# A change to a kernel

A Trainium2 kernel in raw Bass. Each change is traced through the code before it is run; then its result is given, and at the end why.

## The inputs

From the reference program:

~~~python
kernel_name = 'mk_hybrid_d1_jaxref_r8_f1d7cb'
~~~

The reference program's inputs, by name, type and shape:

~~~text
L0_attn_a_hidden_states: float32 [1, 2048, 256]
L0_attn_a_Wq: float32 [256, 384]
L0_attn_a_Wk: float32 [256, 384]
L0_attn_a_Wv: float32 [256, 384]
L0_attn_a_Wa: float32 [256, 6]
L0_attn_a_Wb: float32 [256, 6]
L0_attn_a_Wg: float32 [256, 384]
L0_attn_a_Wo: float32 [384, 256]
L0_attn_a_conv_q: float32 [384, 4]
L0_attn_a_conv_k: float32 [384, 4]
L0_attn_a_conv_v: float32 [384, 4]
L0_attn_a_rms_w: float32 [64]
L0_attn_b_Wq: float32 [256, 256]
L0_attn_b_Wkv: float32 [256, 64]
L0_attn_b_Wk: float32 [64, 256]
L0_attn_b_Wv: float32 [64, 256]
L0_attn_b_Wo: float32 [256, 256]
L0_ffn_gate_up_proj: float32 [8, 352, 256]
L0_ffn_down_proj: float32 [8, 256, 176]
L0_ffn_router_w: float32 [8, 256]
~~~

## The kernel

This version passes the check below. Parts that the changes do not touch are left out, as marked.

~~~python
from contextlib import ExitStack
import numpy as np
import concourse.bass as bass
from concourse import mybir
P = 128
F32 = mybir.dt.float32
F32R = mybir.dt.float32r
BF16 = mybir.dt.bfloat16
I32 = mybir.dt.int32
U32 = mybir.dt.uint32
ALU = mybir.AluOpType
ACT = mybir.ActivationFunctionType
# ... lines 13 to 26 left out
HB, HD = 16, 16
LAT = 64
PERSIST = 16
WIN = PERSIST + 2 * P
HG = HB // 2
STK = 3 * HD
# ... lines 33 to 37 left out
def before(it, k=1, n=1):
    return it * n + k
def build(nc, t, out):
    ctx = ExitStack()
    with ctx:
        def sb(name, shape, dt=F32):
            return ctx.enter_context(nc.sbuf_tensor(name, shape, dt))
# ... lines 45 to 60 left out
        bank = [ctx.enter_context(nc.psum_tensor(f"bank{i}", [P, 2, CH], F32)) for i in range(4)]
# ... lines 62 to 128 left out
        with nc.Block() as block:
            @block.sync
            def _(sp):
                sp.dma_start(ident[:], t["ident"]).then_inc(consts_in, 16)
                for c in range(NCH):
                    tiles = slice(c * TPC, (c + 1) * TPC)
# ... lines 135 to 194 left out
    def sb(name, shape, dt=F32):
        return ctx.enter_context(nc.sbuf_tensor(name, shape, dt))
# ... lines 197 to 272 left out
def recurrence(nc, octx, ctx, wts, x, xn, xTh, xTl, yT, psY, bank, tl, credit, tail_stats_dve, tail_xn_dve, tail_split_dve,
               tail_pool, tail_pe, tail_act, osem, ident, minus_half, m):
    wfh, wfl, wvh, wvl, wgh, wgl, woh, wol, wabh, wabl, sel, selr, headsum, convv, rmsw, sscale = wts
    with ctx:
        def sb(name, shape, dt=F32):
            return ctx.enter_context(nc.sbuf_tensor(name, shape, dt))
# ... lines 279 to 332 left out
        with nc.Block() as block:
            @block.tensor
            def _(pe):
# ... lines 336 to 388 left out
                def squares(it):
                    for g in range(GT):
                        pe.wait_ge(sq_ready, now(it, g + 1, GT))
                        for i in range(TPC):
                            last = pe.matmul(psB[:, 0, i * HA:(i + 1) * HA], sq[:, g, i * P:(i + 1) * P],
                                             headsum[:, g // 2, 0:HA], start=g == 0 and i == 0, stop=g == GT - 1,
                                             skip_group_check=True)
# ... lines 396 to 653 left out
        def sb(name, shape, dt=F32):
            return octx.enter_context(nc.sbuf_tensor("f_" + name, shape, dt))
# ... lines 656 to 667 left out
        self.both = sb("both", [P, NE, TH], BF16)
# ... lines 669 to 729 left out
def uses(n, i, ring):
    return (n - 1 - i) // ring + 1 if n > i else 0
def pe_logits(pe, m, xTh, xTl, h, dst):
    for i in range(NTH):
        cols = slice((h * NTH + i) * P, (h * NTH + i + 1) * P)
        for k in range(KD):
            pe.matmul(dst[:, i * 2 * NE:(i + 1) * 2 * NE], xTh[:, k, cols], m.wr[:, k].rearrange("p a e -> p (a e)"),
                      start=k == 0, stop=True, skip_group_check=True)
            mm = pe.matmul(dst[:, i * 2 * NE:i * 2 * NE + NE], xTl[:, k, cols], m.wr[:, k, 0],
                           start=False, stop=True, skip_group_check=True)
# ... lines 740 to 745 left out
class Routing:
# ... lines 747 to 818 left out
    def shares(self):
        dve, m, h = self.dve, self.m, self.h
        mine = slice(h * NTH, (h + 1) * NTH)
# ... lines 822 to 875 left out
        mm = pe.transpose(psZ[:, k * P:(k + 1) * P], xn[:, c, k * P:(k + 1) * P], ident[:])
# ... lines 877 to 897 left out
        def sb(name, shape, dt=F32):
            return ctx.enter_context(nc.sbuf_tensor(f"f{turn + 1}_{name}", shape, dt))
# ... lines 900 to 1173 left out
    return {
        "wgu": gup.transpose(2, 0, 1).reshape(D, NE * 2 * FH),
        "wd": np.concatenate([np.asarray(a["L0_ffn_down_proj"]).transpose(2, 0, 1),
                              np.zeros((FH, NE, 2 * FH - D), np.float32)], 2).reshape(FH, NE * 2 * FH),
        "wr": np.asarray(a["L0_ffn_router_w"]).T,
        "lower": lower,
        "tri": np.triu(np.ones((P, P), np.float32), 1),
        "tile": np.arange(SLOT_TILES, dtype=np.float32).reshape(1, -1),
    }
class AttentionConstants:
    names = ("bkv", "bq", "bk", "bv", "bo")
    def __init__(self, nc, ctx, t, osem):
        def sb(name, shape, dt=F32):
            return ctx.enter_context(nc.sbuf_tensor("b_" + name, shape, dt))
        def sem(name):
            return osem("b_" + name)
        shapes = {"bkv": [P, KD, LAT], "bq": [P, KD, D], "bk": [LAT, D], "bv": [LAT, D], "bo": [P, KD, D]}
        self.src = t
        self.wh = {n: sb(n + "h", shapes[n], F32R) for n in self.names}
        self.wl = {n: sb(n + "l", shapes[n], F32R) for n in self.names}
        self.maskf = sb("maskf", [P, 2, P])
        self.maskT = sb("maskT", [P, 2, P], BF16)
        self.eye = sb("eye", [P, P], BF16)
        self.eye8 = sb("eye8", [P, HB // 2, PERSIST], BF16)
        self.later = sb("later", [P, P], I32)
        self.QS, self.KS = sb("QS", [P, HB // 2, 6 * P], F32R), sb("KS", [P, HB // 2, 6 * P], F32R)
        self.w_in = {n: sem("in_" + n) for n in self.names}
        self.mask_in, self.wh_done, self.wl_done = sem("mask_in"), sem("wh"), sem("wl")
        self.q_pads, self.k_pads, self.masks_done = sem("q_pads"), sem("k_pads"), sem("masks")
    def raw_in(self, flat):
        self.raw = {"bkv": flat[:, 0:128].rearrange("p (k c) -> p k c", k=KD),
                    "bq": flat[:, 128:640].rearrange("p (k c) -> p k c", k=KD),
                    "bk": flat[0:LAT, 640:896], "bv": flat[0:LAT, 896:1152],
                    "bo": flat[:, 128:640].rearrange("p (k c) -> p k c", k=KD)}
    def load(self, sp):
        for n in self.names[:-1]:
            src = self.src[n].rearrange("(k p) m -> p k m", p=P) if n in ("bq", "bkv") else self.src[n]
            sp.dma_start(self.raw[n], src).then_inc(self.w_in[n], 16)
        sp.dma_start(self.maskf[:], self.src["bmask"]).then_inc(self.mask_in, 16)
        sp.dma_start(self.later[:], self.src["blater"]).then_inc(self.mask_in, 16)
    def load_last(self, sp):
        sp.wait_ge(self.wl_done, 2)
        sp.dma_start(self.raw["bo"], self.src["bo"].rearrange("(k p) m -> p k m", p=P)).then_inc(self.w_in["bo"], 16)
    def weight_high(self, act, i):
        n = self.names[i]
        act.wait_ge(self.w_in[n], 16)
        act.activation(self.wh[n][:], self.raw[n], ACT.Copy).then_inc(self.wh_done, 1)
    def weight_low(self, dve, i):
        n = self.names[i]
        dve.wait_ge(self.wh_done, i + 1)
        dve.tensor_tensor(self.wl[n][:], self.raw[n], self.wh[n][:].bitcast(F32), ALU.subtract).then_inc(self.wl_done, 1)
    def constants(self, dve, ident):
        dve.wait_ge(self.mask_in, 32)
        dve.tensor_copy(self.maskT[:], self.maskf[:]).then_inc(self.masks_done, 1)
        dve.tensor_copy(self.eye[:], ident[:]).then_inc(self.masks_done, 1)
        dve.tensor_copy(self.eye8[:], ident[:, 0:PERSIST].unsqueeze(1).broadcast_to([P, HB // 2, PERSIST])).then_inc(self.masks_done, 1)
    def pads(self, pool):
        for rows in (slice(32, 64), slice(96, 128)):
            pool.memset(self.KS[rows].bitcast(F32), 1.0).then_inc(self.k_pads, 1)
        for rows in (slice(32, 64), slice(96, 128)):
            pool.memset(self.QS[rows].bitcast(F32), 0.0).then_inc(self.q_pads, 1)
        pool.wait_ge(self.k_pads, 2)
        pool.wait_ge(self.q_pads, 2)
def attention(nc, at, routing, back, x, xn, xTh, xTl, stats, meanvar, vareps, rstd, minus_half, bank, sem, ident):
    NB = T // P
    NHC = NB // 2
    RING = 6
    SLOTS = HB // 2
    NQUAD = SLOTS // 2
    HV1 = HD + 1
    CG = 32
    SCALE = HD ** -0.5
    LEAD = 2
    ctx = ExitStack()
    with ctx:
        def sb(name, shape, dt=F32):
            return ctx.enter_context(nc.sbuf_tensor("b_" + name, shape, dt))
        wh, wl, maskT, eye, eye8, later, QS, KS = at.wh, at.wl, at.maskT, at.eye, at.eye8, at.later, at.QS, at.KS
        wl_done, masks_done, q_pads, k_pads = at.wl_done, at.masks_done, at.q_pads, at.k_pads
        lath, latl = sb("lath", [LAT, 2 * P], F32R), sb("latl", [LAT, 2 * P], F32R)
# ... lines 1254 to 1260 stand in the diff
        prob = sb("prob", [P, 2, 2, 2 * 2 * P])
        pp = sb("pp", [P, 2 * P])
        m = sb("m", [P, 2, SLOTS])
        mp = sb("mp", [P, 2, SLOTS])
        nm = sb("nm", [P, 2, HB])
        nmT = sb("nmT", [HB, 2, P], F32R)
        rinv = sb("rinv", [P, HB])
        on = sb("on", [P, D])
        oTh, oTl = sb("oTh", [P, KD, P], F32R), sb("oTl", [P, KD, P], F32R)
        psS, psT = bank[0], bank[1]
        psO, psJ = bank[2][:, 0], bank[2][:, 1]
        psY, psX = bank[3][:, 0], bank[3][:, 1]
        own_s = psS[:].rearrange("p h (i w k) -> p h i w k", i=2, w=2)
        own_t = psT[:].rearrange("p h (i w k) -> p h i w k", i=2, w=2)
        o_heads = psX.rearrange("p (h s) -> p h s", s=CG)
        v_ones, kp_zero, vp_zero = sem("b_v_ones"), sem("b_kp_zero"), sem("b_vp_zero")
        kp_done, vp_in = sem("b_kp"), sem("b_vp_in")
        lat_ready, lath_done, latl_done = sem("b_lat"), sem("b_lath"), sem("b_latl")
        q_ready, qh_done, ql_done = sem("b_q"), sem("b_qh"), sem("b_ql")
        k_ready, kh_done, kl_done = sem("b_k"), sem("b_kh"), sem("b_kl")
        v_ready, v_done = sem("b_v"), sem("b_vdone")
        q_in, k_in = [sem("b_q_in0"), sem("b_q_in1")], [sem("b_k_in0"), sem("b_k_in1")]
        s_ready, sel_done, m_done = sem("b_s"), sem("b_sel"), sem("b_m")
        sp_ready, sp_done, nm_done = sem("b_sp"), sem("b_spdone"), sem("b_nm")
        mt_ready, nmt_done, nm_in = sem("b_mt"), sem("b_nmt"), [sem("b_nm_in0"), sem("b_nm_in1")]
        t_ready, e_done, kept = sem("b_t"), sem("b_e"), sem("b_kept")
        tp_ready, ep_done = sem("b_tp"), sem("b_ep")
        pp_zero, vp_done, pv_done, ot_done, o_ready = sem("b_pp_zero"), sem("b_vp"), sem("b_pv"), sem("b_ot"), sem("b_o")
        ri_done, on_done = sem("b_ri"), sem("b_on")
        oT_ready, oh_done, ol_done = sem("b_oT"), sem("b_oh"), sem("b_ol")
        y_ready, x_new = sem("b_y"), sem("b_x")
        st_done, mv_done = sem("b_st"), sem("b_mv")
        ve_done, rstd_done = sem("b_ve"), sem("b_rstd")
        xn_done, xT_ready, xh_done, xl_done = sem("b_xn"), sem("b_xT"), sem("b_xh"), sem("b_xl")
        def quad(n, u):
            return NQUAD * n + u
        def halves(n):
            return 96 * (n // 2 + 1)
        def ring(n):
            return slice((n % RING) * P, (n % RING + 1) * P)
        def ring2(hc):
            return slice((2 * hc % RING) * P, (2 * hc % RING + 2) * P)
        def xblk(b):
            return x[:, b * D:(b + 1) * D]
        NSTEP = NQUAD + 1
        PERIODS = NB + 4
        ROUTED_AT = NTH + LEAD + 2
        SEND = {}
        for i in range(NTH):
            for c in range(2):
                period, place = divmod(2 * i + c, 3)
                SEND.setdefault((ROUTED_AT + 2 + period, (0, 0, 2)[place]), []).append((i, c))
        PROJ = {}
        for hc in range(1, NHC):
            PROJ[2 * hc - 2, 0] = ("lat", hc)
            PROJ[2 * hc - 2, 2] = ("q", hc)
            PROJ[2 * hc - 2, 4] = ("k", hc)
            PROJ[2 * hc - 1, 2] = ("v", hc)
        def step_of(s):
            return s // NSTEP, s % NSTEP
        UNIT = {step_of(2 + i): NTH + i for i in range(NTH)}
        UNIT_NORM = {step_of(3 + i): NTH + i for i in range(NTH)}
        UNIT_TURNED = {step_of(4 + i): NTH + i for i in range(NTH)}
        UNIT_LOW = {step_of(5 + i): NTH + i for i in range(NTH)}
        with nc.Block() as block:
            @block.sync
            def _(sp):
                def stack_q(hc):
                    sp.wait_ge(ql_done, hc + 1)
                    if hc == 0:
                        sp.wait_ge(q_pads, 2)
                    if hc >= 3:
                        sp.wait_ge(t_ready, quad(2 * hc - 5, NQUAD))
                    for half in range(2):
                        for blk, src in enumerate((qh, ql, qh)):
                            rows = slice(64 * half + HD * blk, 64 * half + HD * blk + HD)
                            sp.dma_start(QS[rows, :, ring2(hc)].bitcast(F32),
                                         src[64 * half:64 * half + 64].bitcast(F32)).then_inc(q_in[hc % 2], 16)
                def stack_k(hc):
                    sp.wait_ge(kl_done, hc + 1)
                    if hc == 0:
                        sp.wait_ge(k_pads, 2)
                    if hc >= 3:
                        sp.wait_ge(t_ready, quad(2 * hc - 4, NQUAD))
                    for half in range(2):
                        for blk, src in enumerate((kh, kh, kl)):
                            rows = slice(64 * half + HD * blk, 64 * half + HD * blk + HD)
                            sp.dma_start(KS[rows, :, ring2(hc)].bitcast(F32),
                                         src[64 * half:64 * half + 64].bitcast(F32)).then_inc(k_in[hc % 2], 16)
                def max_rows(n):
                    sp.wait_ge(nmt_done, n + 1)
                    for half in range(2):
                        row = 64 * half + 3 * HD
                        sp.dma_start(QS[row:row + 1, :, ring(n)].bitcast(F32),
                                     nmT[half * SLOTS:(half + 1) * SLOTS, n % 2].bitcast(F32)).then_inc(nm_in[n % 2], 16)
                stack_q(0)
                stack_k(0)
                sp.wait_ge(v_done, 1)
                sp.wait_ge(vp_zero, 1)
                for i in range(HB // 2):
                    c = i % 4 * CG
                    sp.dma_start(VP[i * PERSIST:(i + 1) * PERSIST, i // 4:NQUAD:2, c:c + HV1],
                                 V[0:PERSIST, 0].rearrange("p (g i) d -> p g i d", g=2)[:, :, i]).then_inc(vp_in, 16)
                for n in range(PERIODS):
                    if 0 <= n - 1 < NB:
                        max_rows(n - 1)
                    hc = n // 2 + 1
                    if hc < NHC and n % 2 == 0:
                        stack_q(hc)
                        stack_k(hc)
            @block.gpsimd
            def _(pool):
                pool.memset(V[:], 1.0).then_inc(v_ones, 1)
# ... lines 1374 to 1380 stand in the diff
                    pool.wait_ge(routing.got[c % GB], 32 * (c // GB + 1))
                for half in range(2):
# ... lines 1383 to 1394 stand in the diff
                        pool.wait_ge(routing.xn_done, NU)
                    pool.tensor_scalar(vareps[:, 0:1], meanvar[:, 0, 1:2], EPS, None, ALU.add).then_inc(ve_done, 1)
                    pool.wait_ge(ve_done, b + 1)
                    pool.wait_ge(xn_done, b)
                    pool.tensor_tensor(rstd[:, 0:1], vareps[:, 0:1], minus_half[:, 0:1], ALU.pow).then_inc(rstd_done, 1)
                def keep(b, u):
                    pool.wait_ge(e_done, quad(b, u + 1))
                    halves_of = prob[:, quad(b, u) % 2].rearrange("p h (i w k) -> p (h i) w k", i=2, w=2)
                    if b > 0:
                        pool.affine_select(halves_of[:, :, 0], halves_of[:, :, 0], [[0, 4], [-1, P]], ALU.is_gt, 0.0,
                                           base=0, channel_multiplier=1)
                    pool.affine_select(halves_of[:, :, 1], halves_of[:, :, 1], [[0, 4], [1, P]], ALU.is_ge, 0.0,
                                       base=0, channel_multiplier=-1).then_inc(kept, 1)
                for n in range(PERIODS):
                    b = n - LEAD
                    for u in range(NSTEP):
                        if 0 <= b < NB and u >= 1:
                            keep(b, u - 1)
                        for i, c in SEND.get((n, u), ()):
                            pool_scatter(pool, routing, xn, 1, 0, i, c)
                        if u == 1 and 0 <= n - 4 < NB:
                            rstd_of(n - 4)
                        if (n, u) in UNIT:
                            c = UNIT[n, u]
                            if c + GB - 1 < NU:
                                pool_gather(pool, routing, back, 0, c + GB - 1)
                            pool_deviation(pool, routing, vareps, meanvar, rstd, minus_half, c)
            @block.tensor
            def _(pe):
                def project(dst, name, c0, c1, hc):
                    n = 0
                    for k in range(KD):
                        for w, xx in ((wh, xTh), (wl, xTh), (wh, xTl)):
                            mm = pe.matmul(dst, w[name][:, k, c0:c1], xx[:, k, hc * 2 * P:(hc + 1) * 2 * P],
                                           start=n == 0, stop=n == 3 * KD - 1)
                            n += 1
                    return mm
                def task(what, hc):
                    if what == "lat":
                        if hc == 0:
                            pe.wait_ge(wl_done, 1)
                        else:
                            pe.wait_ge(v_done, hc)
                        if 2 * hc - 2 >= 5:
                            pe.wait_ge(xl_done, 2 * hc - 6)
                        if hc == NHC // 2:
                            pe.wait_ge(routing.xl_done, NU)
                        project(psJ[0:LAT, 0:2 * P], "bkv", 0, LAT, hc).then_inc(lat_ready, 1)
                    elif what == "q":
                        if hc == 0:
                            pe.wait_ge(wl_done, 2)
                        pe.wait_ge(latl_done, hc + 1)
                        if hc >= 2:
                            pe.wait_ge(nmt_done, 2 * hc - 2)
                        for g in range(KD):
                            mm = project(psJ[:, g * 2 * P:(g + 1) * 2 * P], "bq", g * P, (g + 1) * P, hc)
                        mm.then_inc(q_ready, 1)
                    elif what == "k":
                        if hc == 0:
                            pe.wait_ge(wl_done, 3)
                        pe.wait_ge(ql_done, hc + 1)
                        if 2 * hc - 2 >= 4:
                            pe.wait_ge(xl_done, 2 * hc - 5)
                        for g in range(KD):
                            for n, (w, z) in enumerate(((wh, lath), (wl, lath), (wh, latl))):
                                mm = pe.matmul(psJ[:, g * 2 * P:(g + 1) * 2 * P], w["bk"][:, g * P:(g + 1) * P], z[:],
                                               start=n == 0, stop=n == 2)
                        mm.then_inc(k_ready, 1)
                    else:
                        if hc == 0:
                            pe.wait_ge(wl_done, 4)
                        pe.wait_ge(kl_done, hc + 1)
                        if hc >= 1:
                            pe.wait_ge(nmt_done, 2 * hc - 1)
                        for j in range(2):
                            for n, (w, z) in enumerate(((wh, lath), (wl, lath), (wh, latl))):
                                mm = pe.matmul(psJ[:, j * D:(j + 1) * D], z[:, j * P:(j + 1) * P], w["bv"][:],
                                               start=n == 0, stop=n == 2)
                        mm.then_inc(v_ready, 1)
                def scores(n, u):
                    if u == 0:
                        if n % 2 == 0:
                            pe.wait_ge(q_in[n // 2 % 2], halves(n // 2))
                            pe.wait_ge(k_in[n // 2 % 2], halves(n // 2))
                        if n >= 2:
                            pe.wait_ge(sp_done, n - 1)
                    if n + u > 0:
                        pe.wait_ge(m_done, quad(n, u))
                    if n == 0:
                        for half in range(2):
                            for i in range(2):
                                pe.matmul(own_s[:, half, i, 1], maskT[:, 1], eye[:], start=i == 0, stop=False,
                                          skip_group_check=True)
                    for i in range(2):
                        for half in range(2):
                            rows = slice(64 * half, 64 * half + STK)
                            q = QS[rows, 2 * u + i, ring(n)]
                            if n == 0:
                                mm = pe.matmul(own_s[:, half, i, 1], q, KS[rows, 2 * u + i, ring(n)],
                                               start=False, stop=True, skip_group_check=True)
                            elif n % RING == 0:
                                pe.matmul(own_s[:, half, i, 0], q, KS[rows, 2 * u + i, ring(n - 1)],
                                          start=True, stop=True)
                                mm = pe.matmul(own_s[:, half, i, 1], q, KS[rows, 2 * u + i, ring(n)],
                                               start=True, stop=True)
                            else:
                                both = slice(ring(n - 1).start, ring(n).stop)
                                mm = pe.matmul(psS[:, half, 2 * i * P:2 * (i + 1) * P], q, KS[rows, 2 * u + i, both],
                                               start=True, stop=True)
                    mm.then_inc(s_ready, 1)
# ... lines 1505 to 1511 stand in the diff
                        mm = pe.matmul(psS[:, 0, s * 2 * PERSIST:(s + 1) * 2 * PERSIST], QS[:, s, ring(n)],
                                       KP[:, s], start=n > 1, stop=True, skip_group_check=True)
                    mm.then_inc(sp_ready, 1)
                def transposed(b, u):
                    if u == 0:
                        if b == 0:
                            pe.wait_ge(nm_in[0], 32)
                        else:
                            pe.wait_ge(ep_done, b)
                    else:
                        pe.wait_ge(e_done, quad(b, u))
                    for i in range(2):
                        for w in range(2):
                            if b == 0 and w == 0:
                                continue
                            for half in range(2):
                                rows = slice(64 * half, 64 * half + 64)
                                mm = pe.matmul(own_t[:, half, i, w], KS[rows, 2 * u + i, ring(b - 1 + w)],
                                               QS[rows, 2 * u + i, ring(b)], start=True, stop=True)
                    mm.then_inc(t_ready, 1)
                def transposed_persist(b):
                    pe.wait_ge(nm_in[b % 2], 32 * (b // 2 + 1))
                    pe.wait_ge(e_done, quad(b, 0))
                    if b == 1:
                        for g in range(2):
# ... lines 1537 to 1545 stand in the diff
                        pe.wait_ge(pp_zero, 1)
                        pe.wait_ge(vp_in, 16 * HB // 2)
                    else:
# ... lines 1549 to 1557 stand in the diff
                        pe.wait_ge(v_done, b // 2 + 1)
                    pe.wait_ge(kept, quad(b, u + 1))
                    for w in range(2):
                        if b == 0 and w == 0:
                            continue
                        for i in range(2):
                            for half in range(2):
                                j = 2 * i + half
                                c = (2 * i + w) * P
                                mm = pe.matmul(psO[CG * j:CG * j + HV1, u * P:(u + 1) * P], V[:, (b - 1 + w) % RING, 4 * u + j],
                                               prob[:, quad(b, u) % 2, half, c:c + P],
                                               start=False, stop=True, skip_group_check=True)
                    mm.then_inc(pv_done, 1)
                def values_back(b):
                    pe.wait_ge(ot_done, b + 1)
                    if b == 0:
                        pe.wait_ge(routing.xl_done, NU)
                    else:
                        pe.wait_ge(on_done, b)
                    for u in range(NQUAD):
                        mm = pe.transpose(psX[:, u * P:(u + 1) * P], OT[:, u * P:(u + 1) * P], ident[:])
                    mm.then_inc(o_ready, 1)
                def max_transposed(n):
                    pe.wait_ge(nm_done, n + 1)
                    if n % 2 == 1 and n // 2 + 2 <= NHC - 1:
                        pe.wait_ge(latl_done, n // 2 + 3)
                    elif n % 2 == 0 and n // 2 + 1 <= NHC - 1:
                        pe.wait_ge(kl_done, n // 2 + 2)
                    elif n >= 4:
                        pe.wait_ge(xl_done, n - 3)
                    pe.transpose(psJ[0:HB, 0:P], nm[:, n % 2], ident[:]).then_inc(mt_ready, 1)
                def out_transposed(b):
                    pe.wait_ge(on_done, b + 1)
                    if b > 0:
                        pe.wait_ge(x_new, b)
                    for k in range(KD):
                        mm = pe.transpose(psY[:, k * P:(k + 1) * P], on[:, k * P:(k + 1) * P], ident[:])
                    mm.then_inc(oT_ready, 1)
                def project_out(b):
                    pe.wait_ge(ol_done, b + 1)
                    if b == 0:
                        pe.wait_ge(wl_done, 5)
                    n = 0
                    for k in range(KD):
                        for oo, w in ((oTh, wh), (oTl, wh), (oTh, wl)):
                            mm = pe.matmul(psY[:, D:2 * D], oo[:, k], w["bo"][:, k], start=n == 0, stop=n == 3 * KD - 1)
                            n += 1
                    mm.then_inc(y_ready, 1)
                def tail_transposed(b):
                    pe.wait_ge(xn_done, b + 1)
                    hc = (b + 4) // 2 + 1 if b % 2 == 0 else (b + 5) // 2
                    if hc < NHC:
                        pe.wait_ge(ql_done if b % 2 == 0 else v_done, hc + 1)
                    else:
                        pe.wait_ge(nmt_done, min(b + 4, NB))
                    for k in range(KD):
                        mm = pe.transpose(psJ[:, k * P:(k + 1) * P], xn[:, b, k * P:(k + 1) * P], ident[:])
                    mm.then_inc(xT_ready, 1)
                for what in ("lat", "q", "k", "v"):
                    task(what, 0)
                pe.wait_ge(masks_done, 3)
                for n in range(PERIODS):
                    b = n - LEAD
                    for u in range(NSTEP):
                        if n < NB:
                            if u < NQUAD:
                                scores(n, u)
                            elif n >= 1:
                                scores_persist(n)
                        if 0 <= b < NB:
                            if (n, u) == (ROUTED_AT, 1):
                                pe.wait_ge(routing.route, routed(1, 0, TAKEN))
                            if (n, u) == (ROUTED_AT + 1, 1):
                                pe.wait_ge(routing.route, routed(1, 0, COPIED))
                            if u > 0:
                                transposed(b, u - 1)
                            elif b >= 1:
                                transposed_persist(b)
                            if (n, u) == (ROUTED_AT, 0):
                                pe.wait_ge(xl_done, NTH)
                                pe_logits(pe, routing, xTh, xTl, 0, psT[:, 1])
                            if (n, u) == (ROUTED_AT + 1, 0):
                                pe_ranks(pe, routing, 1, 0, psT[:, 1])
# ... lines 1641 to 1644 left out
                        if u == 0 and 0 <= b - 1 < NB:
                            values(b - 1, NQUAD - 1)
# ... lines 1647 to 1664 left out
            def _(act):
                def task(what, hc):
# ... lines 1667 to 1681 left out
                    else:
# ... lines 1683 to 1685 left out
                        if hc >= 3:
                            act.wait_ge(pv_done, quad(2 * hc - 4, NQUAD))
# ... lines 1688 to 1690 left out
                def expo(b, u):
# ... lines 1692 to 1698 left out
                    else:
                        ins = act.activation(dst, psT[:], ACT.Exp, scale=SCALE)
                    ins.then_inc(e_done, 1)
                def expo_persist(b):
                    act.wait_ge(tp_ready, b)
                    act.wait_ge(vp_done, b)
                    act.activation(pp[:], psT[:, 0, 0:2 * P], ACT.Exp, scale=SCALE).then_inc(ep_done, 1)
                def values_out(b):
                    act.wait_ge(pv_done, quad(b, NQUAD))
                    if b > 0:
                        act.wait_ge(o_ready, b)
                    act.activation(OT[:], psO, ACT.Copy).then_inc(ot_done, 1)
# ... lines 1711 to 1749 left out
            def _(dve):
# ... lines 1751 to 1770 left out
                def maxima_persist(n):
                    if n >= 2:
                        dve.wait_ge(mt_ready, n - 1)
                    if n == 0:
                        dve.wait_ge(m_done, quad(0, NQUAD))
# ... lines 1776 to 1778 left out
                    dve.tensor_reduce(mp[:].rearrange("p h s -> p s h"),
                                      psS[:, 0, 0:2 * P].rearrange("p (s h c) -> p s h c", h=2, c=PERSIST),
# ... lines 1781 to 1819 left out
                dve.memset(VP[:], 0.0).then_inc(vp_zero, 1)
                dve.memset(pp[:], 0.0).then_inc(pp_zero, 1)
                first = Routing(dve, routing, 1, 0)
                for n in range(PERIODS):
                    b = n - LEAD
                    for u in range(NSTEP):
                        if n < NB:
                            if u < NQUAD:
# ... lines 1828 to 1832 left out
                        if (n, u) == (ROUTED_AT, 0):
                            first.take(psT[:, 1])
# ... lines 1835 to 1838 left out
                        if (n, u) == (ROUTED_AT + 1, 0):
                            first.take_counts(psT[:, 1])
# ... lines 1841 to 1867 left out
def attention_inputs(a):
# ... lines 1869 to 1872 left out
    heads = [g_ * 8 + half * 4 + j for j in range(4) for g_ in range(2) for half in range(2)]
# ... lines 1874 to 1888 left out
~~~

## The check

Each version is built for the chip and then run in the instruction-level simulator with its race detector on. The run must end, and the outputs must be finite and agree with the reference within bounds. A version can fail by a data race, a semaphore race, a deadlock, NaN or inf, wrong values, a read of memory that it has not written, or a refusal by the build. The simulator fills memory that was never written with NaN and refuses most reads of bytes that still belong to an earlier tile.

## Change 1, to the kernel above

~~~diff
--- before.py
+++ after.py
@@ -1254,7 +1254,7 @@
         qh, ql = sb("qh", [P, KD, 2 * P], F32R), sb("ql", [P, KD, 2 * P], F32R)
         kh, kl = sb("kh", [P, KD, 2 * P], F32R), sb("kl", [P, KD, 2 * P], F32R)
         KP = sb("KP", [P, SLOTS, 2 * PERSIST], F32R)
-        KPT = sb("KPT", [P, SLOTS, P], F32R)
+        KPT = sb("KPT", [P, SLOTS, 2 * PERSIST])
         V = sb("V", [P, RING, HB, HV1])
         VP = sb("VP", [P, NQUAD, 4 * CG])
         OT = sb("OT", [P, NQUAD * P])
@@ -1374,7 +1374,7 @@
                 for c in range(NTH, NTH + GB - 1):
                     pool_gather(pool, routing, back, 0, c)
                 pool.memset(KP[:].bitcast(F32), 0.0).then_inc(kp_zero, 1)
-                pool.memset(KPT[:].bitcast(F32), 0.0).then_inc(kp_zero, 1)
+                pool.memset(KPT[:], 0.0).then_inc(kp_zero, 1)
                 pool.wait_ge(k_in[0], 96)
                 pool.wait_ge(kp_zero, 2)
                 for c in range(NTH, NTH + GB - 1):
@@ -1383,12 +1383,9 @@
                     r = 64 * half
                     pool.tensor_copy(KP[r:r + STK, :, half * PERSIST:(half + 1) * PERSIST],
                                      KS[r:r + STK, :, 0:PERSIST]).then_inc(kp_done, 1)
-                    for i in range(NQUAD):
-                        c = (2 * i + half) * PERSIST
-                        pool.tensor_copy(KPT[r:r + STK + 1].rearrange("p (g i) c -> p g i c", g=2)[:, :, i, c:c + PERSIST],
-                                         KS[r:r + STK + 1].rearrange("p (g i) c -> p g i c", g=2)[:, :, i, 0:PERSIST])\
-                            .then_inc(kp_done, 1)
-                pool.wait_ge(kp_done, 2 * (NQUAD + 1))
+                    pool.tensor_copy(KPT[r:r + STK + 1, :, half * PERSIST:(half + 1) * PERSIST],
+                                     KS[r:r + STK + 1, :, 0:PERSIST].bitcast(F32)).then_inc(kp_done, 1)
+                pool.wait_ge(kp_done, 4)
                 def rstd_of(b):
                     pool.wait_ge(mv_done, b + 1)
                     if b == 0:
@@ -1505,7 +1502,7 @@
                 def scores_persist(n):
                     pe.wait_ge(m_done, quad(n, NQUAD))
                     if n == 1:
-                        pe.wait_ge(kp_done, 2 * (NQUAD + 1))
+                        pe.wait_ge(kp_done, 4)
                         pe.matmul(psS[:, 0, 0:2 * P], maskT[:, 1],
                                   eye[:, 0:PERSIST].unsqueeze(1).broadcast_to([P, HB, PERSIST]), start=True, stop=True)
                     for s in range(SLOTS):
@@ -1537,9 +1534,9 @@
                             pe.matmul(psT[:, 0, g * P:(g + 1) * P], eye8[:].rearrange("p i c -> p (i c)"), maskT[:, 1],
                                       start=g == 0, stop=True, skip_group_check=True)
                     for s in range(SLOTS):
-                        g = s // NQUAD
-                        mm = pe.matmul(psT[:, 0, g * P:(g + 1) * P], KPT[:, s], QS[:, s, ring(b)],
-                                       start=b > 1 and s % NQUAD == 0, stop=s % NQUAD == NQUAD - 1, skip_group_check=True)
+                        g, i = divmod(s, NQUAD)
+                        mm = pe.matmul(psT[CG * i:CG * (i + 1), 0, g * P:(g + 1) * P], KPT[:, s], QS[:, s, ring(b)].bitcast(F32),
+                                       start=b > 1, stop=True, skip_group_check=True)
                     mm.then_inc(tp_ready, 1)
                 def values_persist(b):
                     if b == 0:
@@ -1549,9 +1546,9 @@
                         pe.wait_ge(ep_done, b)
                         pe.wait_ge(ot_done, b)
                     for u in range(NQUAD):
-                        g = u // 2
-                        mm = pe.matmul(psO[:, u * P:(u + 1) * P], VP[:, u], pp[:, g * P:(g + 1) * P],
-                                       start=u == 0, stop=True, skip_group_check=True)
+                        g, rows = u // 2, slice(64 * (u % 2), 64 * (u % 2) + 64)
+                        mm = pe.matmul(psO[:, u * P:(u + 1) * P], VP[rows, u], pp[rows, g * P:(g + 1) * P],
+                                       start=True, stop=True, skip_group_check=True)
                     mm.then_inc(vp_done, 1)
                 def values(b, u):
                     if u == 0 and b % 2 == 0:
~~~

### Trace

1. The hunks, in order.
- `KPT` goes from `[P, SLOTS, P]` F32R to `[P, SLOTS, 2 * PERSIST]` F32, which is 8 × 32 words per partition.
- The `KPT` memset loses its bitcast. `kp_zero` is unchanged.
- Four `KPT` copies per half become one. The `kp_done` wait on Pool goes from 10 to 4.
- The PE wait on `kp_done` in `scores_persist` goes from 10 to 4.
- `transposed_persist` writes `psT[CG * i:CG * (i + 1), 0, ...]` from a 32-column `KPT[:, s]` and an F32 view of `QS`, with `start=b > 1`.
- `values_persist` contracts over 64 rows, `VP[rows, u]` and `pp[rows, ...]`, with `start=True` on all four matmuls into `psO`.

2. Constants. `HB` = 16, `SLOTS` = 8, `NQUAD` = 4, `STK` = 48, `CG` = 32, `HV1` = 17. `OT` is `[P, NQUAD * P]` and is copied whole from `psO`, so `psO = bank[2][:, 0]` is 512 fp32 columns: one 2 KiB bank per partition. SBUF use shrinks.

3. `kp_done`. Each half now gives one `KP` increment and one `KPT` increment, so two halves give 4. Both waits ask for 4, the full count, so neither can pass early or hang. `pool.wait_ge(kp_zero, 2)` still stands between the memsets and the copies. The eight removed copies carried no waits.

4. `KPT` contents. Half 0 writes rows 0:49, columns 0:16. Half 1 writes rows 64:113, columns 16:32. The source `KS[r:r + 49, :, 0:16]` has shape [49, 8, 16], as does the destination, and both are F32. The memset covers every other word with 0. PE reads `KPT` first in `transposed_persist(1)` at period n = 3, after its wait `kp_done` ≥ 4 at n = 1.

5. Does the score layout in `psT` survive? Before, slot s = 4g + i, half h sat in `KPT` columns (2i + h)·16, so it landed on output partition 32i + 16h + key. Now the output slice starts at 32i and the column is 16h + key, the same partition. Start partitions are 0, 32, 64, 96, and operands are F32 in SBUF with 128 rows. The Trainium skill, "TensorE: Matmul & The Clock Gate", gives an output at partitions `32j:32j+32` as column tiling. All eight matmuls use the same row tile.

6. Written-bits in `psT`. The Trainium skill, "PSUM — Partial Sum Buffer", states that a starting matmul clears the bits of the whole bank on the quadrants it writes and leaves the data. It also states that a non-starting matmul adds where a bit is set and overwrites where it is clear.
- b = 1: the mask matmul g = 0 starts and writes columns 0:128. g = 1 finds clear bits and overwrites 128:256. All eight score matmuls have `start=False` and add once onto the mask, as wanted.
- b = 2, and likewise the last b: s = 0..3 start in quadrants 0..3 on columns 0:128. s = 4..7 start again on columns 128:256 and clear the first bits, but the data stays and nothing adds later. `expo_persist` reads the right scores.

7. Does the 64-row contraction drop a term? The `VP` load writes rows 16i:16i+16 into `u` in `i // 4:NQUAD:2`. For i = 0..3, rows 0:64 go to u = 0, 2. For i = 4..7, rows 64:128 go to u = 1, 3. The new `rows` are 0:64 for even u and 64:128 for odd u. The omitted rows of `VP` were zero from `dve.memset(VP[:], 0.0)`, so each product is the same in value.

8. Which row tiles now write `psO`? u = 0 has both operands at partition 0 with 64 rows, so it is row tile 0, writing columns 0:128 on all 128 partitions. u = 1 has operands starting at partition 64, so it is row tile 64, writing columns 128:256 of the same bank and the same quadrants. u = 2 and u = 3 repeat the alternation. The four are issued back to back, with no wait between them and one `mm.then_inc(vp_done, 1)` after the last. The Trainium skill, "PSUM — Partial Sum Buffer", quotes that different row tiles cannot access one bank at the same time and that software must synchronise them. It records a collision for such writes into one bank × quadrant, and different addresses do not help. Before the change all four used 128 rows, a single tile. Where the kernel alternates halves elsewhere, as in `own_t[:, half, i, w]`, each half goes to its own bank. Here nothing separates u = 0 from u = 1, so this is an unordered bank conflict on the first call. For b = 0 the waits `pp_zero` ≥ 1 and `vp_in` ≥ 128 come only before the loop.

9. Written-bits in `psO`. Before, only u = 0 started, and u = 1..3 overwrote on clear bits, so all 512 columns ended with bits set. Now each matmul has M = 128 and clears the whole bank on four quadrants. After u = 3 only columns 384:512 have bits set.

10. What `values(b, u)` does next, with `start=False`. For u = 0, j = 0..3, it writes quadrant j, columns 0:128, rows 32j:32j+17. The first write there (w = 0, or w = 1 when b = 0) finds clear bits and overwrites the persistent term. The same holds for u = 1 and u = 2, while u = 3 still adds.
- b = 0: `pp` is 0, so nothing is lost.
- b ≥ 1: `pp` holds `Exp` values, so numerator and denominator lose the persistent keys for 12 of 16 heads. The result is finite and wrong.
- The bytes that `values_out` reads were all written by `values_persist`, so no NaN arises.

11. The call site of `values_persist` is in the lines left out. Its `b == 0` branch shows that a call for block 0 exists, ahead of the first block that loses a term.

12. Weighing. Steps 3 to 7 close. Two faults remain. The row-tile conflict of step 8 is present on every schedule, at the first `values_persist`, in block 0. The lost persistent term of step 10 is also certain, but begins at block 1 and shows only at the final comparison. The bank conflict is met first. The forecast is a failure as a PSUM bank conflict among the `psO` matmuls, with wrong values as the next outcome if the detector does not treat two row tiles as unordered.

Verdict before the run: it fails with a data race (chance of passing: 3 in 100).

### Result

The version failed with a data race.

~~~text
PsumBankConflict: PSUM bank conflict (core 0): PE WRITE(bank2) and the earlier PE WRITE(bank2) both use PSUM bank 4, partitions 0-31, and nothing orders them: the earlier instruction is PE instruction #1307 and engine PE is only synchronized with PE instructions through #1290. PSUM collision: two Tensor Engine matmuls from different row tiles (stationary operands at SBUF partitions 0 and 64, tiling mode 64x128) write the same PSUM bank quadrant (partitions 0-127 and 0-127) without ordering. The PE array runs different row tiles of one tiling mode concurrently; on trn2 this is NRT error 1004 (PSUM_COLLISION) at 4 or more fp32 columns per matmul and silently wrong sums at 1-2 columns.
Prior Instruction I-5903 :  PE Matmult wait:S[b_vp_in]>=128 out=[dt.float32@bank2_set:[[1024, 128], [1, 128]]] in=[dt.float32@b_pp_set:[[256, 64], [1, 128]], dt.float32@b_VP_set:[[512, 64], [1, 128]]] start_tensor_calc=True stop_tensor_calc=True tile_size=(64, 128) tile_position=(0, 0) 
Current Instruction I-5904 :  PE Matmult out=[dt.float32@bank2_set+128:[[1024, 128], [1, 128]]] in=[dt.float32@b_pp_set+16384:[[256, 64], [1, 128]], dt.float32@b_VP_set+32896:[[512, 64], [1, 128]]] start_tensor_calc=True stop_tensor_calc=True tile_size=(64, 128) tile_position=(64, 0) 
~~~

## Trying a fix

Step 8 found this fault. Instructions I-5903 and I-5904 are its u = 0 and u = 1: stationary operands at SBUF partitions 0 and 64, mode 64x128, both writing `bank2` (PSUM bank 4). The repair needs one row tile there, and one starting matmul, because of steps 9 and 10.

~~~diff
--- before.py
+++ after.py
@@ -1547,7 +1547,7 @@
                         pe.wait_ge(ot_done, b)
                     for u in range(NQUAD):
-                        g, rows = u // 2, slice(64 * (u % 2), 64 * (u % 2) + 64)
-                        mm = pe.matmul(psO[:, u * P:(u + 1) * P], VP[rows, u], pp[rows, g * P:(g + 1) * P],
-                                       start=True, stop=True, skip_group_check=True)
+                        g = u // 2
+                        mm = pe.matmul(psO[:, u * P:(u + 1) * P], VP[:, u], pp[:, g * P:(g + 1) * P],
+                                       start=u == 0, stop=True, skip_group_check=True)
                     mm.then_inc(vp_done, 1)
                 def values(b, u):
~~~

All four persistent matmuls now contract 128 rows in one row tile, so queue order suffices. The extra `VP` rows are zero. Only u = 0 clears the bits of `psO`, so `values` adds for every u. The compact `KPT`, its single copy per half and the `kp_done` count of 4 stay. The remaining risk is the new column-tiled F32 product in `transposed_persist`, which the first fault may have hidden; its row tile, layout and bits check out. Chance of passing: 90 in 100.

The patched version passed the check.

The run confirms that one row tile in `values_persist` clears the conflict, and that the compact `KPT`, `kp_done` at 4 and the column-tiled product in `transposed_persist` pass beside it; the patched version was not run on a chip. The patch cures the fault by putting the lines of `values_persist` back as they stood before change 1, and so gives up the 64-row contraction. One row tile is not the only repair, although the text before the patch says that the repair needs it: a semaphore wait between matmuls of different row tiles would also order their writes. No run tested `start=u == 0` apart from the restored 128 rows, so the effect of that flag alone is not proven.

## Why change 1 failed

The deciding rule is in the message and in the Trainium skill, "PSUM — Partial Sum Buffer": different row tiles of one tiling mode run concurrently and must not write one bank quadrant unsynchronised, even at disjoint columns. A chip would be harmed: both give error 1004 at 4 or more fp32 columns, and each matmul writes 128. Before the change, 128 rows put all four matmuls in one row tile, whose writes land in issue order.

The trace in hindsight. Step 8 decided it, and the message confirms it. Step 11 inferred the block 0 call from the `b == 0` branch, the call site being left out; the wait `b_vp_in>=128` on I-5903 settles it. The result also settles the doubt of step 12: the detector treats two row tiles as unordered. The lost term of steps 9 and 10 was not reached, since the run stopped in block 0, and no version shown has that flag alone. The patched version keeps the lines cleared in steps 3 to 6, which supports them in the simulator only.

To carry over. When a change narrows a matmul's operands to partition slices with different starts, check whether matmuls from different row tiles write the same PSUM bank and quadrant with no wait that orders them. When it sets `start=True` on more matmuls in a bank, check whether a later `start=False` matmul was meant to add onto columns whose bits are now cleared.
